# A change to a kernel

A Trainium2 kernel in raw Bass. Each change is traced through the code before it is run; then its result is given, and at the end why.

## The inputs

From the reference program:

~~~python
kernel_name = 'mk_gnn_ffn_d2_gnn_r8_7cca6f'
~~~

The reference program's inputs, by name, type and shape:

~~~text
x: float32 [1250, 1024]
src: int32 [21250]
dst: int32 [21250]
L0_gnn_W1: float32 [1024, 512]
L0_gnn_b1: float32 [512]
L0_gnn_Wg: float32 [4, 1024, 1]
L0_gnn_bg: float32 [4, 1]
L0_ffn_W: float32 [1024, 1024]
L0_ffn_Wp: float32 [256, 1024]
L0_ffn_bp: float32 [256]
L0_ffn_sim: float32 [256, 4]
L0_ffn_temp: float32 [1]
L0_ffn_Wd0: float32 [1, 1024]
L0_ffn_Wu0: float32 [1024, 1]
L0_ffn_Wd1: float32 [2, 1024]
L0_ffn_Wu1: float32 [1024, 2]
L0_ffn_Wd2: float32 [4, 1024]
L0_ffn_Wu2: float32 [1024, 4]
L0_ffn_Wd3: float32 [8, 1024]
L0_ffn_Wu3: float32 [1024, 8]
L1_gnn_W_self0: float32 [1024, 1024]
L1_gnn_W_neigh0: float32 [1024, 1024]
L1_gnn_b0: float32 [1024]
L1_gnn_W_self1: float32 [1024, 1024]
L1_gnn_W_neigh1: float32 [1024, 1024]
L1_gnn_b1: float32 [1024]
L1_ffn_router_w: float32 [8, 1024]
L1_ffn_w1: float32 [8, 1024, 512]
L1_ffn_b1: float32 [8, 512]
L1_ffn_w2: float32 [8, 512, 1024]
L1_ffn_b2: float32 [8, 1024]
~~~

## The kernel

This version passes the check below. Parts that the changes do not touch are left out, as marked.

~~~python
from contextlib import ExitStack, contextmanager
import concourse.bass as bass
from concourse import mybir
from concourse.alu_op_type import AluOpType as ALU
ACT = mybir.ActivationFunctionType
F32, F16, I32 = mybir.dt.float32, mybir.dt.float16, mybir.dt.int32
AX_X = mybir.AxisListType.X
NODES, D = 1250, 1024
NT, TP = 10, 128
NP = NT * TP
CC = 512
assert NP >= NODES + 2
P = 128
# ... lines 14 to 16 left out
EDGES, EP = 21250, 125
NCH = EDGES // EP
assert NCH * EP == EDGES
WIN = 50
NWIN = NODES // WIN
OHR = 2
GC = 5
NGR = NCH // GC
assert NGR * GC == NCH
HALF = 5 * TP
PROJ = 256
RANKS = (1, 2, 4, 8)
NR = sum(RANKS)
NE = 8
CAP = max(1, int(NODES * 2.0 / NE) + 1)
SLOT = -(-CAP // 3)
GS = 1024.0
EPS = 1e-5
SA, SW = 16.0, 256.0
UNSCALE = 1.0 / (SA * SW)
class Steps:
    def __init__(self, eng, sem):
        self.eng, self.sem, self.at, self.local = eng, sem, 0, 0
    def link(self, ins):
        ins.then_inc(self.sem, 1)
        self.at, self.local = self.at + 1, self.local + 1
        self.eng.wait_ge(self.sem, self.at)
    @contextmanager
    def loop(self, start, end, per):
        before, outer = self.at, self.local
        with self.eng.Fori(start, end) as i:
            self.at, self.local = before + (i - start) * per, 0
            yield i
            assert self.local == per, (self.local, per)
        self.at, self.local = before + (end - start) * per, outer + (end - start) * per
def tile_of(t, i):
    if isinstance(i, int):
        return t[:, i]
    v = t[:, bass.ds(i, 1)]
    names = "abc"[: len(v.shape) - 2]
    return v.rearrange(f"p o {' '.join(names)} -> p (o {names[0]}) {' '.join(names[1:])}" if names else "p o -> p o")
STEP = 3
CUTS = 2 ** STEP - 1
BITS = 30
LINKS = 14
PACK = 64
# ... lines 63 to 68 stand in the diff
    with loop(0, NT // 2 - 1, per) as r:
        stats(r + 1), tr(r, 1), ln(r + 1, 0), work(r, 0)
        tr(r + 1, 0), ln(r + 1, 1), work(r, 1)
    tr(NT // 2 - 1, 1), work(NT // 2 - 1, 0), work(NT // 2 - 1, 1)
def staged_late(loop, stats, tr, ln, steps, per=0):
    last = NT // 2 - 1
    def work(i, j, first=False):
        for step, lag in steps:
            if lag == 0:
                step(i, j)
            elif lag == -2:
                if not (isinstance(i, int) and i == last):
                    step(i + 1, j)
            elif not first:
                step(*((i, 0) if j == 1 else (i - 1, 1)))
    stats(0), ln(0, 0), ln(0, 1), tr(0, 0)
    stats(1), tr(0, 1), ln(1, 0), work(0, 0, True)
    with loop(0, last - 1, per) as r:
        tr(r + 1, 0), ln(r + 1, 1), work(r, 1)
        stats(r + 2), tr(r + 1, 1), ln(r + 2, 0), work(r + 1, 0)
    tr(last, 0), ln(last, 1), work(last - 1, 1)
    tr(last, 1), work(last, 0)
    work(last, 1)
    for step, lag in steps:
        if lag == 1:
            step(last, 1)
def chained(loop, steps, per=0, early=None):
    def at(i, j, t=None):
        for step, lag in steps:
            if t is None or 0 <= t - lag < NT:
                step(*((i, j) if lag == 0 else (i - 1, j) if lag == 2 else (i, 0) if j == 1 else (i - 1, 1)))
    at(0, 0, 0), at(0, 1, 1)
    if early:
        early()
    with loop(1, NT // 2, per) as r:
        at(r, 0), at(r, 1)
    at(NT // 2, 0, NT), at(NT // 2, 1, NT + 1)
def flow(loop, load, store, again):
    load(1, 0), load(1, 1), load(2, 0), store(0, 0)
    with loop(0, 2) as r:
        load(r + 2, 1), store(r, 1), again(r + 1, 0)
        load(r + 3, 0), store(r + 1, 0), again(r + 1, 1)
    load(4, 1), store(2, 1), again(3, 0)
    for i in (3, 4):
        store(i, 0), again(i, 1), store(i, 1)
        if i == 3:
# ... lines 115 to 119 left out
        load(r + 3, 1), store(r + 1, 0), again(r + 1, 1)
    store(2, 1), again(3, 0), store(3, 0), again(3, 1), store(3, 1), again(4, 0), ahead()
    store(4, 0), again(4, 1), store(4, 1)
def trailing(loop, work, tr, per=0):
    work(0, 0)
    with loop(0, NT // 2 - 1, per) as r:
        work(r, 1), tr(r, 0)
        work(r + 1, 0), tr(r, 1)
    work(NT // 2 - 1, 1), tr(NT // 2 - 1, 0), tr(NT // 2 - 1, 1)
def over_experts(loop, first, body, last, per=0):
    first()
    with loop(0, 2, per) as r:
        body(r, 0, 2)
        body(r, 1, 2)
    body(2, 0, 2)
    body(2, 1, 1)
    body(3, 0, 0)
    last(3, 1)
def after(i, j):
    return (i, 1) if j == 0 else (i + 1, 0)
def none(*_):
    pass
def build(nc, a):
    with ExitStack() as ctx:
        group = [ctx]
        def sb(name, shape, dt):
            return group[-1].enter_context(nc.sbuf_tensor(name, shape, dt))
        def sem(name):
            return ctx.enter_context(nc.semaphore(name))
        def sem2(name):
            return [sem(f"{name}{j}") for j in range(2)]
        def dram(name, shape, dt):
            return nc.dram_tensor(name, shape, dt).ap()
        x1_d = dram("x1_d", (NP, H), F32)
        xg_d = dram("xg_d", (NP, H), F32)
        out_d = nc.dram_tensor("out", (NP, D), F32, kind="ExternalOutput").ap()
        x2_d = dram("x2_d", (NP, D), F32)
        self_d = dram("self_d", (NP, D), F32)
        h_d = dram("h_d", (NP, 2 * D), F16)
        ps = ctx.enter_context(nc.psum_tensor("ps", [P, 8, 512], F32))
        def bank16(b):
            return ps[:, b, :].bitcast(F16)
        adj = sb("adj", [TP, NT, NP], F16)
        dinv_row = sb("dinv_row", [P, NP], F32)
        ident = sb("ident", [P, P], F32)
# ... lines 165 to 171 stand in the diff
        place = sb("place", [TP, NT, 2, 8], F32)
        tot = sb("tot", [TP, NT, 8], F32)
        posn = sb("posn", [TP, NT, 8], F32)
        sidx = sb("sidx", [SLOT, 2, 3], I32)
        thr = sb("thr", [TP, 5, 8], I32)
        nd = sb("nd", [TP, 3, 8], F32)
        bits = sb("bits", [TP, CUTS, 8], I32)
        low_bit = sb("low_bit", [TP, 8], I32)
        tri16 = sb("tri16", [TP, P], F16)
        tokg = sb("tokg", [TP, NT, 8, 4], F16)
        iota3 = sb("iota3", [TP, 3 * SLOT], F16)
        pads = sb("pads", [SLOT, 3], F32)
        eb1 = sb("eb1", [P, 8, 4], F32)
        lst = sb("lst", [SLOT, 2, 3, 4], F32)
        idx = sb("idx", [SLOT, 2, 3], I32)
        gate = sb("gate", [SLOT, 2, 3], F32)
        sgate = sb("sgate", [SLOT, 2, 3], F32)
        live = sb("live", [TP, 2], F32)
        pidx = sb("pidx", [P, 1], F32)
        bstat = sb("bstat", [TP, 2, 2, 6], F32)
        mv = sb("mv", [TP, 2, 2], F32)
        lnv = sb("lnv", [TP, 5, 2], F32)
        wa = sb("wa", [P, 2, KT, 1024], F16)
        gAL = ctx.enter_context(ExitStack())
        group.append(gAL)
        w1 = wa[:, 0, :, :].rearrange("p (s k) n -> p s (k n)", s=2).rearrange("p s (k n) -> p s k n", n=H)
        w1t = wa[:, 1, :, :].rearrange("p k n -> p (k n)").bitcast(F32).rearrange("p (k n) -> p k n", n=D)
# ... lines 199 to 205 stand in the diff
        bg = sb("bg", [TP, HOPS], F32)
        wg = sb("wg", [P, 4, 8], F32)
        mi = sb("mi", [P, 16], F32)
        gA = ExitStack()
        group.append(gA)
        w1f = sb("w1f", [P, 2, KT // 2, H], F32)
        b1 = sb("b1", [TP, H], F32)
        b1col = sb("b1col", [P, 4], F32)
        bw = sb("bw", [TP, 8], F32)
        v1 = sb("v1", [P, KT, 8], F32)
        v1s = sb("v1s", [P, KT, 16], F16)
        oh_x = sb("oh_x", [P, NGR, GC, P], F16)
        oh_s = oh_x[0:EP]
        xt = oh_x[:].rearrange("p g c n -> p (g c n)")[:, 0:2 * NT * D].bitcast(F32).rearrange("p (t n) -> p t n", n=D)
        dist = sb("dist", [EP, 2, GC, P], F16)
        bstat_a = sb("bstat_a", [TP, NT, 2, 6], F32)
        mv_a = sb("mv_a", [TP, NT, 2], F32)
        lnv_a = sb("lnv_a", [TP, 5, NT], F32)
        y = sb("y", [TP, 2, D], F32)
        yh = sb("yh", [TP, 2, D], F16)
        yl = sb("yl", [TP, 2, D], F16)
        yT = sb("yT", [P, 2, 2, KT, P], F16)
        pt = sb("pt", [TP, 2, 16], F32)
        src_i = sb("src_i", [EP, NCH], I32)
        dst_i = sb("dst_i", [EP, NCH], I32)
        rng_i = sb("rng_i", [NGR, GC * EP], I32)
        rng = w1f[0:NGR, 0].rearrange("p k n -> p (k n)")[:, 0:GC * EP]
        src_f = sb("src_f", [EP, NCH], F32)
        dst_f = sb("dst_f", [EP, NCH], F32)
        shi = sb("shi", [EP, NCH], F32)
        shw = sb("shw", [EP, NCH], F32)
        slo = sb("slo", [EP, NGR, GC], F32)
        code = sb("code", [EP, 2, NGR, GC], F32)
        ctmp = sb("ctmp", [EP, 2, NCH], F32)
        wneg = sb("wneg", [EP, 2], F32)
        io_i = sb("io_i", [P, 512], I32)
        iota128 = sb("iota128", [EP, P], F16)
        iotaw = sb("iotaw", [EP, NT * WIN], F16)
        winlo = sb("winlo", [P, NWIN], F32)
        winneg = sb("winneg", [P, NWIN], F32)
        grid = sb("grid", [P, 1], F32)
        cmm = sb("cmm", [NGR, 2], F32)
        wtmp = sb("wtmp", [NGR, 2, NWIN], F32)
        cand = sb("cand", [NGR, P], F32)
        rmin = sb("rmin", [P, 1], F32)
        rrow = sb("rrow", [1, P], F32)
        lohi_f = sb("lohi_f", [1, 2, NWIN], F32)
        lohi = sb("lohi", [1, NWIN], I32)
        oh_d = sb("oh_d", [EP, OHR, GC, NT * WIN], F16)
        zero16 = sb("zero16", [EP, NT * WIN], F16)
        dcol = sb("dcol", [TP, NT], F32)
        gA.close()
# ... lines 258 to 264 stand in the diff
        acur = sb("acur", [TP, NT], F32)
        bcur = sb("bcur", [TP, NT], F32)
        gp2 = gp[:].rearrange("p a b t n -> p a (b t) n")
        hopd = hop[:].rearrange("p a t h (d n) -> p a t (h d) n", n=P)
        th = sb("th", [TP, 2, HALF], F32)
        hm = sb("hm", [TP, 2, HALF], F32)
        xh = [gp[:, part, HOPS % 2].rearrange("p t n -> p (t n)").bitcast(F32).rearrange("p (t n) -> p t n", n=H)
              for part in range(2)]
        gL.close()
        group.pop()
        gAL.close()
        group.pop()
        gBE = ctx.enter_context(ExitStack())
        group.append(gBE)
        wb = sb("wb", [P, 2, KT, 1024], F16)
        gBC = ExitStack()
        group.append(gBC)
        tb = sb("tb", [P, 2, KT, NT, P], F16)
        cx = sb("cx", [P, 2, D], F32)
        cy = sb("cy", [TP, 1, D], F32)
        cr = sb("cr", [TP, 2, D], F32)
        bias = sb("bias", [TP, D], F32)
        btT = tb[:].rearrange("p a k t n -> p (a k t n)")[:, 0:4 * KT * P].rearrange("p (j a k n) -> p j a k n", j=2, a=2, n=P)
        wpf = tb[:].rearrange("p a k t n -> p (a k t n)")[:, 2 * 4 * KT * P:2 * 4 * KT * P + 2 * KT * (PROJ + NR)].bitcast(
            F32).rearrange("p (k n) -> p k n", k=KT)
        gB = ExitStack()
        group.append(gB)
        byh = sb("byh", [TP, 2, D], F16)
        byl = sb("byl", [TP, 2, D], F16)
        wp = sb("wp", [P, 2, KT, PROJ + NR], F16)
        bp = sb("bp", [TP, PROJ], F32)
        simn = sb("simn", [TP, 4, PROJ], F32)
        junk = sb("junk", [TP, PROJ], F32)
        q = sb("q", [TP, PROJ], F32)
        wu = sb("wu", [48, D], F32)
        wus = sb("wus", [48, D], F16)
        wul = sb("wul", [48, D], F16)
        masku = sb("masku", [48, 4], F32)
        zcat = sb("zcat", [TP, 2, 48], F16)
        zT = sb("zT", [48, P], F16)
        zr = sb("zr", [TP, 2, 16], F32)
        sml = sb("sml", [TP, 48], F32)
        sm4 = sb("sm4", [TP, 8, 4], F32)
        first4 = sb("first4", [TP, 4], F32)
        gB.close()
        group.pop()
# ... lines 311 to 355 left out
        class LN:
            def __init__(self, n, dmas=1, x=0, stats=0, ln=0, turns=0):
                self.dmas = dmas
                self.x0, self.r, self.n, self.m = x, stats, ln, turns
                self.mm, self.out = sem(f"s_{n}_mm"), sem(f"s_{n}_out")
# ... lines 361 to 372 left out
        s_dl, s_dex, s_sc, s_dc, s_rw, s_cm, s_cnt = (sem("s_" + n) for n in ("dl", "dex", "sc", "dc", "rw", "cm", "cnt"))
# ... lines 374 to 376 left out
        s_etr, s_eev, s_f1, s_f2, s_gelu, s_ehi, s_elo = (sem("s_" + n) for n in ("etr", "eev", "f1", "f2", "gelu", "ehi", "elo"))
        s_y, s_yg, s_scat, s_scd, s_wld, s_whi, s_wlo, s_b2 = (
            sem("s_y"), sem("s_yg"), sem("s_scat"), sem("s_scd"), sem2("s_wld"), sem("s_whi"), sem("s_wlo"), sem2("s_b2"))
        s_bc, s_bcc, s_wp, s_wpf, s_wf, s_ws0, s_wn0, s_ws1, s_wn1 = (sem("s_" + n) for n in ("bc", "bcc", "wp", "wpf", "wf", "ws0", "wn0", "ws1", "wn1"))
        s_pj, s_pjf, s_ss, s_nrm, s_lg, s_ex, s_zc, s_zt, s_ztc, s_bout = (
            sem("s_" + n) for n in ("pj", "pjf", "ss", "nrm", "lg", "ex", "zc", "zt", "ztc", "bout"))
# ... lines 383 to 385 left out
        s_edges, s_slo, s_ohs, s_cand, s_candT, s_rmin, s_row, s_lohi = (
            sem("s_" + n) for n in ("edges", "slo", "ohs", "cand", "candT", "rmin", "row", "lohi"))
        s_ohd, s_gfree, s_win, s_winev = sem("s_ohd"), sem("s_gfree"), sem("s_win"), sem("s_winev")
        s_deg, s_degi, s_dct, s_dis0, s_dis = (sem("s_" + n) for n in ("deg", "degi", "dct", "dis0", "dis"))
        s_hopz, s_gp, s_a, s_abc, s_arow = (sem("s_" + n) for n in ("hopz", "gp", "a", "abc", "arow"))
        s_gp0, s_prow, s_cols = sem("s_gp0"), sem("s_prow"), sem("s_cols")
        s_th, s_hm, s_hhi, s_hlo, s_half, s_gev, s_pmm, s_ghi = (
            sem("s_" + n) for n in ("th", "hm", "hhi", "hlo", "half", "gev", "pmm", "ghi"))
# ... lines 394 to 438 left out
        def transposes(pe, L, i, j, hi, lo):
# ... lines 440 to 442 left out
            for part, y_ in enumerate((hi, lo)):
                for k in range(KT):
                    ins = pe.transpose(bank16(part)[:, k * P:k * P + TP], y_[:, k * P:(k + 1) * P],
                                       ident16[0:TP, 0:TP])
            ins.then_inc(L.tr, 1)
        def evacuate(eng, copy, L, i, j, part, dst):
            t = 2 * i + j
            eng.wait_ge(L.tr, L.m + t + 1)
            copy(dst, bank16(part).rearrange("p (k n) -> p k n", n=P)[:, :, 0:TP]).then_inc(L.ev, 1)
        def group_range(eng, regs, w):
            both = eng.value_load(lohi[0:1, bass.ds(w, 1)], min_val=1, max_val=PACK * NGR)
            first, after_last = regs
            eng.reg_mov(first, both // PACK)
            eng.reg_mov(after_last, both % PACK)
            return eng.snap(first, min_val=0, max_val=NGR - 1), eng.snap(after_last, min_val=1, max_val=NGR)
        block = ctx.enter_context(nc.Block())
        @block.gpsimd
        def _(g):
            step = Steps(g, s_pool)
            link = step.link
            g.memset(one32[:], 1.0)
            g.memset(ones16[:], 1.0)
            g.memset(zero16[:], 0.0)
            g.memset(adj[:, :, NODES:NP], 0.0)
            g.memset(yT[:], 0.0)
            link(g.memset(ident[:], 0.0))
            link(g.affine_select(out=ident[:], in_=ident[:], compare_op=ALU.not_equal, fill=1.0, base=0,
                                 pattern=[[-1, P]], channel_multiplier=1))
            link(g.tensor_copy(ident16[:], ident[:]))
            link(g.iota(io_i[0:EP, 0:P], [[1, P]], base=0, channel_multiplier=0))
            link(g.tensor_copy(iota128[:], io_i[0:EP, 0:P]))
            link(g.iota(io_i[0:EP, 0:NT * WIN], [[CW, NT], [1, WIN]], base=1, channel_multiplier=0))
            link(g.tensor_copy(iotaw[:], io_i[0:EP, 0:NT * WIN]))
            link(g.iota(io_i[:, 0:NWIN], [[WIN, NWIN]], base=0, channel_multiplier=0))
            link(g.tensor_copy(winlo[:], io_i[:, 0:NWIN]))
            link(g.tensor_scalar(winneg[:], winlo[:], -1.0, None, ALU.mult))
            link(g.iota(io_i[:, 0:1], [[1, 1]], base=0, channel_multiplier=1))
            link(g.tensor_copy(pidx[:], io_i[:, 0:1]))
            link(g.tensor_copy(grid[:], pidx[:]))
            link(g.iota(io_i[0:TP, 0:NT], [[TP, NT]], base=0, channel_multiplier=1))
            for e in range(NE):
                ins = g.tensor_copy(tokg[:, :, e, 0], io_i[0:TP, 0:NT])
            link(ins)
            for c in range(3):
                link(g.iota(io_i[0:TP, 0:SLOT], [[1, SLOT]], base=c * SLOT + 1, channel_multiplier=0))
                link(g.tensor_copy(iota3[:, c * SLOT:(c + 1) * SLOT], io_i[0:TP, 0:SLOT]))
            g.memset(iota3[:, CAP:3 * SLOT], -5.0)
            link(g.memset(tri16[:], 1.0))
            link(g.affine_select(out=tri16[:], in_=tri16[:], compare_op=ALU.is_gt, fill=0.0, base=0,
                                 pattern=[[1, P]], channel_multiplier=-1))
            link(g.memset(pads[:], 0.0))
            link(g.iota(io_i[0:SLOT, 0:1], [[1, 1]], base=NODES - (CAP - 2 * SLOT), channel_multiplier=1))
            link(g.tensor_copy(pads[:, 2:3], io_i[0:SLOT, 0:1]))
            link(g.affine_select(out=pads[:, 2:3], in_=pads[:, 2:3], compare_op=ALU.is_ge, fill=0.0,
                                 base=-(CAP - 2 * SLOT), pattern=[[1, 1]], channel_multiplier=1))
            link(g.memset(live[:], 1.0))
# ... lines 499 to 505 stand in the diff
                def load(c, j):
                    g.dma_start(stage[:, j, 0:width], src(c)).then_inc(s_stage[j], 16)
                def split(c, j, u):
                    g.wait_ge(s_stage[j], 16 * u)
                    g.sem_inc(s_tick, 1)
                    st = stage[:, j, 0:width]
                    link(g.tensor_scalar(st, st, SW ** 0.5, SW ** 0.5, ALU.mult, ALU.mult))
                    link(g.tensor_copy(hi(c), st))
                    link(g.tensor_tensor(lo(c), st, hi(c), ALU.subtract))
                    g.sem_inc(done, 1)
                u0 = list(uses)
                load(0, 0), load(1, 1)
                with step.loop(0, n // 2 - 1, 6) as r:
                    for j in range(2):
                        split(2 * r + j, j, r + 1 + u0[j])
                        load(2 * r + 2 + j, j)
                for j in range(2):
                    split(n - 2 + j, j, n // 2 + u0[j])
                    uses[j] += n // 2
            def add_x(i, j):
                t = 2 * i + j
                g.wait_ge(A.out, t + 3)
                g.tensor_tensor(tile_of(xt, t)[:, 0:H], tile_of(xt, t)[:, 0:H], tile_of(gn, t), ALU.add).then_inc(s_A_add, 1)
            staged(lambda a_, b_, _: g.Fori(a_, b_), none, none, lambda i, j: ln_low(g, A, i, j, y, yh[:, j, :], yl[:, j, :]),
                   add_x)
            def codes(w, j):
                if not (isinstance(w, int) and w < 2):
                    g.wait_ge(s_win, w - 1)
                    g.sem_inc(s_tick, 1)
                link(g.tensor_copy(wneg[:, j:j + 1], winneg[0:EP, w:w + 1] if isinstance(w, int) else
                                   winneg[0:EP, bass.ds(w, 1)]))
                g.sem_inc(s_tick, 1)
                link(g.tensor_scalar(ctmp[:, j, :], dst_f[:], wneg[:, j:j + 1], -1.0, ALU.add, ALU.max))
                g.sem_inc(s_tick, 1)
                link(g.tensor_scalar(ctmp[:, j, :], ctmp[:, j, :], float(WIN), None, ALU.min))
                g.tensor_tensor(code[:, j].rearrange("p g c -> p (g c)"), ctmp[:, j, :], shw[:], ALU.add).then_inc(s_code, 1)
            g.wait_ge(s_shw, 1)
            codes(0, 0), codes(1, 1)
            with step.loop(1, NWIN // 2, 6) as r:
                codes(2 * r, 0), codes(2 * r + 1, 1)
            codes(NWIN - 1, 0)
            g.wait_ge(s_win, NWIN)
            for j in range(2):
                g.wait_ge(s_A_st[j], 16 * (NT // 2))
            g.sem_inc(s_hopz, 1)
# ... lines 551 to 572 left out
            for part in range(1, 4):
                link(g.tensor_copy(tokg[:, :, :, part], tot[:]))
                if part < 3:
                    link(g.tensor_tensor(tot[:], tot[:], tokg[:, :, :, part], ALU.subtract))
# ... lines 577 to 603 left out
        def _(sp):
# ... lines 605 to 637 left out
            for t, s_ in ((bp[:], a["bp"].partition_broadcast(TP)),
# ... lines 639 to 641 left out
                sp.dma_start(t, s_).then_inc(s_bc, 16)
# ... lines 643 to 743 left out
        def _(pe):
# ... lines 745 to 750 left out
            for k in range(4):
                ins = pe.matmul(ps[0:TP, 7, 0:8], b1col[:, k:k + 1].to_broadcast([P, TP]), wg[:, k, :],
# ... lines 753 to 757 left out
            def products(i, j):
# ... lines 759 to 762 left out
                for k in range(KT):
                    for part, ws in ((0, (0, 1)), (1, (0,))):
                        lhs = yT[:, j, part, k, :]
# ... lines 766 to 768 left out
                        width = 16 if part == 0 else 8
                        ins = pe.matmul(ps[:, 4 + j, 0:width], lhs, v1s[:, k, 0:width], start=(k == 0 and part == 0),
                                        stop=(k == KT - 1), skip_group_check=True)
# ... lines 772 to 775 left out
            pe.transpose(ps[0:P, 6, 0:NGR], cand[:], ident[0:NGR, 0:NGR]).then_inc(s_candT, 1)
            pe.wait_ge(s_rmin, 1)
            pe.matmul(ps[0:1, 7, 0:P], rmin[:, 0:1], ident[:], start=True, stop=True).then_inc(s_row, 1)
# ... lines 779 to 783 left out
            def windows(w0, w1_):
                with pe.Fori(w0, w1_) as w:
# ... lines 786 to 791 left out
                    with pe.Fori(lo, hi) as gr:
                        n = pe.snap(count, min_val=0, max_val=NGR * NWIN)
                        pe.wait_ge(s_ohd, n + 1)
                        for c in range(GC):
                            ins = pe.matmul(acc, tile_of(oh_s[:, :, c, :], gr), tile_of(oh_d[:, :, c, :], n % OHR),
                                            start=False, stop=False, skip_group_check=True)
                        ins.then_inc(s_gfree, 1)
                        pe.reg_add(count, count, 1)
                    pe.matmul(acc, zero16[:, 0:P], zero16[:], start=False, stop=True).then_inc(s_win, 1)
            def degrees(c):
                w_ = min(CC, NP - CC * c)
                for t in range(NT):
                    ins = pe.matmul(ps[:, 4 + c, 0:w_], ones16[0:TP, :], adj[:, t, CC * c:CC * c + w_],
                                    start=(t == 0), stop=(t == NT - 1))
                ins.then_inc(s_deg, 1)
            early = -(-2 * CC // WIN)
            windows(0, early + 2)
            pe.wait_ge(s_winev, early + 2)
            degrees(0), degrees(1)
            windows(early + 2, NWIN)
            pe.wait_ge(s_winev, NWIN + 2)
            degrees(2)
            pe.wait_ge(s_degi, 1)
            for t in range(NT):
                ins = pe.matmul(ps[0:TP, 3, t:t + 1], dinv_row[0:1, t * TP:(t + 1) * TP], one32[:], start=True, stop=True)
            ins.then_inc(s_dct, 1)
            def broadcast_a():
                for t in range(NT):
                    ins = pe.matmul(ps[0:TP, 5 + t // 4, (t % 4) * TP:(t % 4 + 1) * TP],
                                    acur[:, t:t + 1].to_broadcast([TP, TP]), ident[0:TP, 0:TP], start=True, stop=True)
                ins.then_inc(s_a, 1)
            def tile_hop(k, h, g, d, ring):
                if g == 0:
                    pe.wait_ge(s_gev, 10 * k + 5 * h + d + 1)
                for s_ in range(5 * g, 5 * g + 5):
                    wh, wl = (tile_of(hopd[:, part, s_, :, :], 5 * h + d) for part in range(2))
                    gh, gl = (tile_of(gp2[:, part], ring * NT + s_) for part in range(2))
                    acc = ps[:, d, :] if isinstance(d, int) else ps[:, bass.ds(d, 1), :].rearrange("p o n -> p (o n)")
                    pe.matmul(acc, wh, gh, start=(s_ == 0), stop=False, skip_group_check=True)
                    pe.matmul(acc, wh, gl, start=False, stop=False, skip_group_check=True)
                    ins = pe.matmul(acc, wl, gh, start=False, stop=(s_ == NT - 1), skip_group_check=True)
                if g == 1:
                    ins.then_inc(s_half, 1)
            def sources(k, h, g):
                pe.wait_ge(s_hlo, NT * (2 * k + h) + 5 * g + 7)
                pe.wait_ge(s_gp, 2 * k + g + 1)
                pe.sem_inc(s_tick, 1)
            def half_hop(k, h, ring):
                for g in range(2):
                    sources(k, h, g)
# ... lines 842 to 854 stand in the diff
                half_hop(k, 0, k % 2)
                pe.wait_ge(s_hlo, NT * (2 * k + 2) + 2)
                pe.sem_inc(s_tick, 1)
                chain()
# ... lines 859 to 866 stand in the diff
                pe.wait_ge(s_abc, k + 2)
                broadcast_a()
                with pe.Fori(3, 5) as d:
                    tile_hop(k, 1, 0, d, k % 2)
                sources(k, 1, 1)
                with pe.Fori(0, 5) as d:
                    tile_hop(k, 1, 1, d, k % 2)
            half_hop(HOPS - 1, 0, (HOPS - 1) % 2)
            half_hop(HOPS - 1, 1, (HOPS - 1) % 2)
            def wide(lhs, w, b, last=True):
                for k in range(KT):
                    for part, ws in ((0, (0, 1)), (1, (0,))):
                        for w_ in ws:
                            for c in range(2):
                                ins = pe.matmul(ps[:, b + c, :], lhs(part, k), w[:, w_, k, c * 512:(c + 1) * 512],
                                                start=(k == 0 and part == 0 and w_ == 0),
                                                stop=(last and k == KT - 1 and part == 1))
                return ins
            pe.wait_ge(s_wf, KT)
            pe.wait_ge(s_wp, 2)
            def ffn(i, j):
                t = 2 * i + j
                pe.wait_ge(B.ev, 2 * (B.m + t) + 4)
                pe.wait_ge(s_pjf, t + 1)
                n = 0
                for k in range(KT):
                    for part, w_ in ((0, 0), (0, 1), (1, 0)):
                        ins = pe.matmul(ps[:, 6, 0:PROJ + NR], btT[:, j, part, k, :], wp[:, w_, k, :],
                                        start=(n == 0), stop=(n == 3 * KT - 1))
                        n += 1
                ins.then_inc(s_pj, 1)
            def dense(i, j):
                t = 2 * i + j
                pe.wait_ge(B.out, t + 1)
                wide(lambda part, k: btT[:, j, part, k, :], wa, 2 + 2 * j, last=False)
            def turn_down(i, j):
                t = 2 * i + j
                pe.wait_ge(s_zc, t + 1)
                pe.sem_inc(s_tick, 1)
                pe.transpose(bank16(7)[0:48, 0:TP], zcat[:, j], ident16[0:TP, 0:TP]).then_inc(s_zt, 1)
            def up(i, j):
                t = 2 * i + j
                pe.wait_ge(s_bcc, 1)
                pe.wait_ge(s_ztc, t + 1)
                for c in range(2):
                    ins = pe.matmul(ps[:, 2 + 2 * j + c, :], zT[:], wus[:, c * 512:(c + 1) * 512], start=False, stop=True)
# ... lines 913 to 916 left out
            def own(S, w, i, j):
                t = 2 * i + j
                pe.wait_ge(S.out, t + 1)
                wide(lambda part, k: tile_of(tb[:, part, k], t), w, 2 + 2 * j).then_inc(S.mm, 1)
# ... lines 921 to 923 left out
            def means(l):
                for c in range(3):
                    w_ = min(CC, NP - CC * c)
                    with pe.Fori(0, KT // 2) as r:
                        for j in range(2):
                            f = 2 * r + j
                            pe.wait_ge(s_M_m, KT * (3 * l + c) + f + 1)
                            for s_ in range(NT):
                                for part in range(2):
                                    ins = pe.matmul(ps[:, 6 + j, 0:w_], nm[:, part, s_, bass.ds(f * P, P)],
                                                    adj[:, s_, CC * c:CC * c + w_], start=(s_ == 0 and part == 0),
                                                    stop=(s_ == NT - 1 and part == 1))
                            ins.then_inc(s_M_mm, 1)
            def neighbours(l, i, j):
                t = 2 * i + j
                pe.wait_ge(N[l].out, t + 1)
                wide(lambda part, k: tile_of(tb[:, part, k], t), wa, 2 + 2 * j).then_inc(N[l].mm, 1)
# ... lines 941 to 956 left out
            def route(i, j):
# ... lines 958 to 960 left out
                for k in range(KT):
                    pe.matmul(ps[:, 6 + j, 0:16], dyT[:, j, 0, k, :], rws[:, k, :], start=(k == 0), stop=(k == KT - 1),
                              skip_group_check=True)
                    ins = pe.matmul(ps[:, 6 + j, 0:8], dyT[:, j, 1, k, :], rws[:, k, 0:8], start=False, stop=(k == KT - 1),
                                    skip_group_check=True)
# ... lines 966 to 979 left out
            pe.matmul(ps[0:TP, 7, 0:NT * W2], tri16[:, 0:TP], marks_flat, start=True, stop=False, skip_group_check=True)
            for d in range(1, NT):
                pe.matmul(ps[0:TP, 7, d * W2:NT * W2], ones16[0:TP, 0:TP], marks_flat[:, 0:(NT - d) * W2],
                          start=False, stop=False, skip_group_check=True)
            equal = ps[0:TP, 7, 0:NT * W2].rearrange("p (t k n) -> p t k n", k=2, n=NE)[:, :, 1, :]
            for t in range(NT):
                ins = pe.matmul(equal, ones16[0:TP, 0:TP], marks[:, t, 0, :].unsqueeze(1).to_broadcast([TP, NT, NE]),
                                start=False, stop=(t == NT - 1), skip_group_check=True)
# ... lines 988 to 999 left out
            def turn(i, j):
# ... lines 1001 to 1005 left out
                for c in range(3):
                    if c:
                        pe.wait_ge(s_gelu, 4 * e + 2 * c)
                    for part in range(2):
                        for k in range(KT):
                            ins = pe.transpose(bank16(2 * c + part)[:, k * P:k * P + SLOT],
                                               gx[:, j, c, part * D + k * P:part * D + (k + 1) * P], ident16[0:SLOT, 0:SLOT])
                    ins.then_inc(s_etr, 1)
            def ffn1(i, j):
# ... lines 1015 to 1017 left out
                for h in range(4):
                    pe.wait_ge(s_gelu, 4 * e + h + 1)
                    for k in range(KT):
                        for w_, part in ((0, 0), (0, 1), (1, 0)):
                            ins = pe.matmul(ps[:, 2 + h, 0:3 * SLOT], w1b[:, j, w_, k * H + h * P:k * H + (h + 1) * P],
                                            tkT[:, j, part, k, :], start=(k == 0 and w_ == 0 and part == 0),
                                            stop=(k == KT - 1 and w_ == 1))
                    ins.then_inc(s_f1, 1)
            def ffn2(i, j):
# ... lines 1027 to 1029 left out
                for c in range(3):
                    for o in range(2):
                        pe.wait_ge(s_y, 6 * e + 2 * c + o + 1)
                        for h in range(4):
                            for part, w_ in ((0, 0), (0, 1), (1, 0)):
                                ins = pe.matmul(ps[0:SLOT, 6 + o, :], hT[:, part, h, c * SLOT:(c + 1) * SLOT],
                                                w2b[:, j, w_, h * D + o * 512:h * D + (o + 1) * 512],
                                                start=(h == 0 and part == 0 and w_ == 0), stop=(h == 3 and part == 1))
# ... lines 1038 to 1051 left out
        def _(s):
# ... lines 1053 to 1088 left out
            def copy_arow(k):
                s.wait_ge(s_a, k + 1)
                for c in range(3):
                    w_ = min(CC, NP - CC * c)
                    ins = s.activation(arow[:, CC * c:CC * c + w_], ps[0:TP, 5 + c, 0:w_], ACT.Copy)
# ... lines 1094 to 1228 left out
        def _(v):
# ... lines 1230 to 1244 left out
            for c in range(2):
                v.wait_ge(s_w1h, c + 1)
                hi, lo = (w1[:, part, c * KT // 2:(c + 1) * KT // 2, :] for part in range(2))
# ... lines 1248 to 1332 left out
            v.tensor_scalar(dsc[:], dis[:], 1.0 / (2 * SA), None, ALU.mult)
            link(v.tensor_scalar(dis16[:], dis[:], SA, None, ALU.mult))
            v.sem_inc(s_gp0, 1)
            def split_products():
                link(v.tensor_tensor(pnew[:], pcol[:], dis16[:].unsqueeze(2).to_broadcast([TP, NT, 8]), ALU.mult))
                link(v.tensor_copy(pp[:, :, 0:8], pnew[:]))
                link(v.tensor_tensor(pp[:, :, 8:16], pnew[:], pp[:, :, 0:8], ALU.subtract))
            def columns(k):
                v.tensor_copy(acur[:], pcol[:, :, bass.ds(k, 1)].rearrange("p t o -> p (t o)"))
                v.tensor_scalar(bcur[:], pcol[:, :, bass.ds(k + HOPS, 1)].rearrange("p t o -> p (t o)"),
                                bg[:, bass.ds(k, 1)], None, ALU.add).then_inc(s_abc, 1)
            def hop_half(k, h):
                with v.Fori(0, NT // 2) as r:
                    for j in range(2):
                        n = NT * (2 * k + h) + 2 * r + j
                        v.wait_ge(s_th, n + 1)
                        v.wait_ge(s_hhi, n + 1)
                        v.wait_ge(s_hlo, n + 1)
                        v.scalar_tensor_tensor(hm[:, j, :], tile_of(adj[:, :, h * HALF:(h + 1) * HALF], 2 * r + j), 2.0,
                                               th[:, j, :], ALU.mult, ALU.mult).then_inc(s_hm, 1)
                    for j in range(2):
                        n = NT * (2 * k + h) + 2 * r + j
                        v.wait_ge(s_hhi, n + 3)
                        v.tensor_tensor(tile_of(hop[:, 1, :, h, :], 2 * r + j).rearrange("p (d n) -> p d n", n=P)[:, :, 0:TP],
                                        hm[:, j, :].rearrange("p (d n) -> p d n", n=TP),
                                        tile_of(hop[:, 0, :, h, :], 2 * r + j).rearrange("p (d n) -> p d n", n=P)[:, :, 0:TP],
                                        ALU.subtract).then_inc(s_hlo, 1)
            def new_features(k, h, ring, split=True):
                for d in range(5):
                    t = 5 * h + d
                    v.wait_ge(s_half, 10 * k + t + 6)
                    v.scalar_tensor_tensor(gn[:, t, :], ps[0:TP, d, :], dsc[:, t:t + 1], gn[:, t, :],
                                           ALU.mult, ALU.add).then_inc(s_gev, 1)
                    if split:
                        v.wait_ge(s_ghi, 10 * (k + 1) + t + 1)
                        ins = v.scalar_tensor_tensor(tile_of(gp2[:, 1], ring * NT + t), gn[:, t, :], dis16[:, t:t + 1],
                                                     tile_of(gp2[:, 0], ring * NT + t), ALU.mult, ALU.subtract)
                if split:
                    ins.then_inc(s_gp, 1)
            v.sem_inc(s_gev, 5)
            v.sem_inc(s_hm, 2)
            v.sem_inc(s_hhi, 2)
            v.sem_inc(s_hlo, 2)
            columns(0)
            v.wait_ge(s_hopz, 1)
            def first_features(g_):
                for t in range(5 * g_, 5 * g_ + 5):
                    v.wait_ge(s_ghi, t + 1)
                    ins = v.scalar_tensor_tensor(gp2[:, 1, t, :], gn[:, t, :], dis16[:, t:t + 1], gp2[:, 0, t, :],
                                                 ALU.mult, ALU.subtract)
                ins.then_inc(s_gp, 1)
            first_features(0), hop_half(0, 0), first_features(1), split_products()
            link(v.reciprocal(dinv_row[:], dinv_row[:]))
# ... lines 1386 to 1395 stand in the diff
                split_products()
                v.sem_inc(s_tick, 1)
                hop_half(k + 1, 0)
                new_features(k, 1, (k + 1) % 2)
            hop_half(HOPS - 1, 1)
            for h in range(2):
                new_features(HOPS - 1, h, 0, False)
                v.wait_ge(s_xgl[h], 16)
                v.wait_ge(s_gev, 10 * (HOPS - 1) + 5 * h + 10)
                v.tensor_tensor(xh[h], xh[h], gn[:, 5 * h:5 * h + 5, :], ALU.add).then_inc(s_gn, 1)
            v.wait_ge(s_xg[0], 16)
            v.sem_inc(B.out, 2), v.sem_inc(s_pjf, 1)
            def constants():
                v.memset(zT[:], 0.0)
                v.memset(zcat[:], 0.0)
                link(v.memset(wus[:], 0.0))
                v.wait_ge(s_bc, 96)
                NW = 3 * NR
                v.tensor_scalar(masku[:, 2:3], pidx[0:48, :], float(NR), None, ALU.is_ge)
                link(v.tensor_scalar(masku[:, 3:4], pidx[0:48, :], float(2 * NR), None, ALU.is_lt))
                link(v.tensor_tensor(masku[:, 0:1], masku[:, 2:3], masku[:, 3:4], ALU.mult))
                v.tensor_scalar(masku[:, 1:2], masku[:, 0:1], -1.0, 1.0, ALU.mult, ALU.add)
                link(v.tensor_scalar(wu[0:NW, :], wu[0:NW, :], SW, None, ALU.mult))
                link(v.tensor_copy(wus[0:NW, :], wu[0:NW, :]))
                link(v.tensor_tensor(wul[0:NW, :], wu[0:NW, :], wus[0:NW, :], ALU.subtract))
                link(v.tensor_scalar(wul[0:NW, :], wul[0:NW, :], masku[0:NW, 0:1], None, ALU.mult))
                link(v.scalar_tensor_tensor(wus[0:NW, :], wus[0:NW, :], masku[0:NW, 1:2], wul[0:NW, :], ALU.mult, ALU.add))
                v.sem_inc(s_bcc, 1)
                for e in range(4):
                    link(v.tensor_tensor_reduce(junk[:], simn[:, e, :], simn[:, e, :], 1.0, 0.0, ALU.mult, ALU.add, sml[:, e:e + 1]))
                link(v.tensor_scalar(sml[:, 8:9], sml[:, 40:41], LOGIT_MAX, None, ALU.min))
                v.sem_inc(s_ss, 1)
                v.wait_ge(s_nrm, 1)
                link(v.tensor_scalar(sml[:, 4:8], sml[:, 4:8], 1e-12, None, ALU.max))
                link(v.reciprocal(sml[:, 20:24], sml[:, 4:8]))
                link(v.tensor_scalar(sml[:, 24:28], sml[:, 20:24], sml[:, 9:10], None, ALU.mult))
                for e in range(4):
                    ins = v.tensor_scalar(simn[:, e, :], simn[:, e, :], sml[:, 24 + e:25 + e], None, ALU.mult)
                    v.memset(first4[:, e:e + 1], float(4 - e))
                link(ins)
            def low_b(i, j):
                if isinstance(i, int) and (i, j) == (0, 0):
                    v.wait_ge(s_xg[1], 16)
                ln_low(v, B, i, j, cy, byh[:, j, :], byl[:, j, :])
                if isinstance(i, int) and (i, j) == (0, 1):
                    v.wait_ge(s_wp, 1)
                    v.scalar_tensor_tensor(wp[:, 1], wpf, SW, wp[:, 0], ALU.mult, ALU.subtract).then_inc(s_wp, 1)
# ... lines 1443 to 1467 left out
            def gate_b3(i, j):
# ... lines 1469 to 1478 left out
                for e, rank in enumerate(RANKS):
# ... lines 1480 to 1527 left out
            def means(l):
                for c in range(3):
                    nt = min(4, NT - 4 * c)
                    w_ = nt * TP
                    with v.Fori(0, KT // 2) as r:
                        for j in range(2):
# ... lines 1534 to 1537 left out
                            v.tensor_tensor(cx[:, j, 0:w_], ps[:, 6 + j, 0:w_], dinv_row[:, CC * c:CC * c + w_],
                                            ALU.mult).then_inc(s_M_m, 1)
                        for j in range(2):
                            n = KT * (3 * l + c) + 2 * r + j
                            v.wait_ge(s_M_hi, n + 3)
                            v.tensor_tensor(tile_of(tb[:, 1, :, 4 * c:4 * c + nt, :], 2 * r + j)[:, :, 0:TP],
                                            cx[:, j, 0:w_].rearrange("p (t n) -> p t n", n=TP),
# ... lines 1545 to 1615 left out
            def per_expert(x_):
                return x_.unsqueeze(1).to_broadcast([TP, NT, NE])
# ... lines 1618 to 1625 left out
            with step.loop(0, BITS // STEP, 7) as b:
                link(v.tensor_tensor(cuts[:], thr[:, 0, :].unsqueeze(1).to_broadcast([TP, CUTS, NE]), bits[:], ALU.bitwise_or))
                v.tensor_tensor(at_least[:], sc[:].unsqueeze(2).to_broadcast([TP, NT, CUTS, NE]),
                                cuts[:].bitcast(F32).unsqueeze(1).to_broadcast([TP, NT, CUTS, NE]), ALU.is_ge).then_inc(s_cm, 1)
# ... lines 1630 to 1740 left out
~~~

## The check

Each version is built for the chip and then run in the instruction-level simulator with its race detector on. The run must end, and the outputs must be finite and agree with the reference within bounds. A version can fail by a data race, a semaphore race, a deadlock, NaN or inf, wrong values, a read of memory that it has not written, or a refusal by the build. The simulator fills memory that was never written with NaN and refuses most reads of bytes that still belong to an earlier tile.

## Change 1, to the kernel above

~~~diff
--- before.py
+++ after.py
@@ -63,6 +63,7 @@
 CW = WIN + 2
 assert NT * CW < 2048 and NGR < PACK
 BY_DVE = 12
+ROWS = ((0, 3), (3, 2), (5, 3), (8, 2))
 LOGIT_MAX = 4.605170185988092
 def staged(loop, stats, tr, ln, work, per=0):
     stats(0), ln(0, 0), ln(0, 1), tr(0, 0)
@@ -165,7 +166,7 @@
         ident16 = sb("ident16", [P, P], F16)
         ones16 = sb("ones16", [P, P], F16)
         one32 = sb("one32", [1, 1], F32)
-        sel = sb("sel", [16, 8], F32)
+        sel = sb("sel", [P, 8], F32)
         stage = sb("stage", [P, 2, 1024], F32)
         sc = sb("sc", [TP, NT, 8], F32)
         marks = sb("marks", [TP, NT, 2, 8], F16)
@@ -199,7 +200,7 @@
         gn = sb("gn", [TP, NT, H], F32)
         pcol = sb("pcol", [TP, NT, 8], F32)
         pnew = sb("pnew", [TP, NT, 8], F32)
-        pp = sb("pp", [TP, NT, 16], F16)
+        pp = sb("pp", [TP, NT, 32], F16)
         dis = sb("dis", [TP, NT], F32)
         dis16 = sb("dis16", [TP, NT], F32)
         dsc = sb("dsc", [TP, NT], F32)
@@ -258,7 +259,7 @@
         group.pop()
         gL = ExitStack()
         group.append(gL)
-        prow = sb("prow", [16, NT * P], F32)
+        prow = sb("prow", [P, 3 * P], F32)
         hop = sb("hop", [TP, 2, NT, 2, 5 * P], F16)
         gp = sb("gp", [TP, 2, 2, NT, H], F16)
         arow = sb("arow", [TP, NP], F32)
@@ -499,7 +500,11 @@
             link(g.affine_select(out=live[:, 0:1], in_=live[:, 0:1], compare_op=ALU.is_gt, fill=0.0,
                                  base=NODES - (NT - 1) * TP, pattern=[[0, 1]], channel_multiplier=-1))
             link(g.tensor_scalar(live[:, 1:2], live[:, 0:1], 1.0, None, ALU.subtract))
-            link(g.tensor_tensor(sel[:], ident[0:16, 0:8], ident[0:16, 8:16], ALU.add))
+            g.memset(pp[:, :, 16:32], 0.0)
+            link(g.tensor_tensor(sel[:], ident[:, 0:8], ident[:, 8:16], ALU.add))
+            for q in range(1, 4):
+                link(g.tensor_tensor(sel[:], sel[:], ident[:, 32 * q:32 * q + 8], ALU.add))
+                link(g.tensor_tensor(sel[:], sel[:], ident[:, 32 * q + 8:32 * q + 16], ALU.add))
             g.sem_inc(s_const, 1)
             uses = [0, 0]
             def convert(src, n, width, hi, lo, done):
@@ -842,13 +847,14 @@
                     with pe.Fori(0, 5) as d:
                         tile_hop(k, h, g, d, ring)
             def chain():
-                for t0, n in ((0, 4), (4, 1), (5, 3), (8, 2)):
-                    for s_ in range(NT):
-                        for part, w_ in ((0, 16), (1, 8)):
-                            ins = pe.matmul(ps[0:w_, 5 + t0 // 4, (t0 % 4) * P:(t0 % 4 + n) * P], pp[:, s_, 0:w_],
+                for s_ in range(NT):
+                    for part, w_ in ((0, 32), (1, 8)):
+                        for q, (t0, n) in enumerate(ROWS):
+                            ins = pe.matmul(ps[32 * q:32 * q + w_, 5, 0:n * P], pp[:, s_, 0:w_],
                                             hopd[:, part, s_, t0:t0 + n, :], start=(s_ == 0 and part == 0),
-                                            stop=(s_ == NT - 1), skip_group_check=True)
-                ins.then_inc(s_pmm, 1)
+                                            stop=(s_ == NT - 1), skip_group_check=True, tile_position=(0, 32 * q))
+                            if s_ == NT - 1 and part == 1:
+                                ins.then_inc(s_pmm, 1)
             pe.wait_ge(s_abc, 1)
             broadcast_a()
             with pe.Fori(0, HOPS - 1) as k:
@@ -859,8 +865,10 @@
                 sources(k, 1, 0)
                 tile_hop(k, 1, 0, 0, k % 2)
                 pe.wait_ge(s_prow, k + 1)
-                for t in range(NT):
-                    ins = pe.matmul(ps[0:TP, 5, 8 * t:8 * t + 8], prow[:, t * P:t * P + TP], sel[:], start=True, stop=True)
+                for q, (t0, n) in enumerate(ROWS):
+                    for t in range(n):
+                        ins = pe.matmul(ps[0:TP, 6, 8 * (t0 + t):8 * (t0 + t) + 8], prow[32 * q:32 * q + 16, t * P:t * P + TP],
+                                        sel[32 * q:32 * q + 16, :], start=True, stop=True, tile_position=(32 * q, 0))
                 ins.then_inc(s_cols, 1)
                 with pe.Fori(1, 3) as d:
                     tile_hop(k, 1, 0, d, k % 2)
@@ -1386,10 +1394,10 @@
             with step.loop(0, HOPS - 1, 5) as k:
                 hop_half(k, 1)
                 new_features(k, 0, (k + 1) % 2)
-                v.wait_ge(s_pmm, k + 1)
-                v.tensor_copy(prow[:], ps[0:16, 5:8, :].rearrange("p b n -> p (b n)")[:, 0:NT * P]).then_inc(s_prow, 1)
+                v.wait_ge(s_pmm, 4 * k + 4)
+                v.tensor_copy(prow[:], ps[:, 5, 0:3 * P]).then_inc(s_prow, 1)
                 v.wait_ge(s_cols, k + 1)
-                link(v.tensor_tensor(pnew[:], ps[0:TP, 5, 0:8 * NT].rearrange("p (t n) -> p t n", n=8),
+                link(v.tensor_tensor(pnew[:], ps[0:TP, 6, 0:8 * NT].rearrange("p (t n) -> p t n", n=8),
                                      dsc[:].unsqueeze(2).to_broadcast([TP, NT, 8]), ALU.mult))
                 link(v.tensor_tensor(pcol[:], pcol[:], pnew[:], ALU.add))
                 columns(k + 1)
~~~

### Trace

1. The hunks in order.
- `ROWS = ((0, 3), (3, 2), (5, 3), (8, 2))`: a new constant, four groups of destination tiles.
- `sel` grows from [16, 8] to [128, 8] fp32.
- `pp` grows from [128, 10, 16] to [128, 10, 32] fp16.
- `prow` changes from [16, 1280] to [128, 384] fp32.
- GpSimd gains a memset of `pp[:, :, 16:32]` and seven linked adds that build `sel` from `ident`.
- `chain()` now writes bank 5 only, in four column tiles, and increments `s_pmm` four times.
- The `sel` matmuls move from bank 5 to bank 6 and use four row tiles. `s_cols` is unchanged.
- VectorE waits `s_pmm >= 4k+4`, copies `ps[:, 5, 0:384]` and reads the columns from bank 6.

2. Space. `pp` gains 320 bytes per partition. `prow` drops from 5120 to 1536 bytes. `sel` stays at 32 bytes per partition. No pressure arises here.

3. Contents of `sel`. The first add gives 1 at (p, p) for p < 8 and at (p, p-8) for 8 <= p < 16. For q = 1, `ident[:, 32:40]` sets rows 32..39 and `ident[:, 40:48]` sets rows 40..47. For q = 3 the columns are 96..104 and 104..112, inside 128. So `sel[32q:32q+16]` holds the old 16x8 pattern in every quadrant. Each add is wrapped in `link`, which waits on `s_pool`, so the in-place chain is ordered. All operands start at partition 0. These links are outside any `step.loop`, so no `per` count changes.

4. The memset of `pp[:, :, 16:32]`. Is it complete before TensorE reads `pp[:, s_, 0:32]`? It carries no increment of its own. The next instruction, `link(g.tensor_tensor(sel...))`, does, and `s_const` follows the last link. The Trainium skill, GPSIMD Engine Reference, states that each Q7 core serves its own 16 partitions and moves to the next instruction only after its share of the current one, and that completion needs all eight cores. The linked add covers all 128 partitions, so its completion follows the memset on every core. TensorE's wait on `s_const` is left out. A later printed path exists: `g.sem_inc(s_hopz, 1)`, `v.wait_ge(s_hopz, 1)`, then the `s_hlo` increments that `chain()` waits for. `pp` is allocated outside `gA`, so it aliases nothing at memset time. VectorE's `split_products` writes only columns 0:16, which are disjoint from the memset.

5. `chain()` shapes. For q = 0 the output is `ps[0:32, 5, 0:384]` with tiles 0..2; q = 1 is `ps[32:64, 5, 0:256]` with tiles 3..4; q = 2 is `ps[64:96, 5, 0:384]` with tiles 5..7; q = 3 is `ps[96:128, 5, 0:256]` with tiles 8..9. No group straddles the h boundary at tile 5 of `hopd`. All widths are at most 512. `tile_position=(0, 32q)` matches the output's start partition, and the operands start at partition 0.

6. Accumulation. `start` is true for s_ = 0, part 0, once per q. The Trainium skill, PSUM — Partial Sum Buffer, says such a matmul clears the bits of the bank only in the quadrants it writes, and that groups in different quadrants of one bank are independent. So the four groups do not disturb each other. Part 0 writes 32 partitions: rows 0:8 are pp_hi·hop_hi, rows 8:16 are pp_lo·hop_hi, rows 16:32 are zero. Part 1 adds pp_hi·hop_lo to rows 0:8. This is the old sum.

7. `s_pmm`. The increments fire at s_ = 9, part 1, for q = 0..3, four per trip. At k = 0 the wait is 4, at k = 1 it is 8, and at the last trip k = HOPS-2 it is 4(HOPS-1). Each value is reached only by the fourth increment of that trip's `chain()`. The next `chain()` needs `s_hlo` counts that VectorE produces after the copy. The wait is unambiguous and cannot stall.

8. The copy `ps[:, 5, 0:3 * P]`. Who wrote `ps[32:64, 5, 256:384]` and `ps[96:128, 5, 256:384]`, which `chain()` skips? `broadcast_a` writes `ps[0:128, 5, (t%4)*128...]` for t = 0..3, all 512 columns, before the loop and in every trip, under the same name `ps`. The bytes are written and finite. They land in `prow[32:64, 256:384]` and `prow[96:128, 256:384]`, and q = 1 and q = 3 read only t = 0, 1, columns 0:256. The stale values go nowhere.

9. Bank 5 and bank 6 against ScalarE's `copy_arow`, which reads banks 5..7. `chain()` follows `s_hlo >= 10(2k+2)+2`, all of VectorE's h = 1 work, which waits on `s_th`. The ScalarE lines that produce `s_th` after `copy_arow` are left out. The changed code narrows the banks `chain()` touches from 5..7 to 5. The bank 6 writes follow `s_prow >= k+1`, later than the point where the old `chain()` wrote bank 6. The next `broadcast_a` overwrites bank 6 only after `s_abc >= k+2`, incremented in `columns(k + 1)`, which comes after the linked read of `ps[0:TP, 6, 0:80]`. That read is closed by `v.wait_ge(s_cols, k + 1)`.

10. Values of the `sel` matmuls. q = 0 writes columns 0:8, 8:16 and 16:24; q = 1 writes 24:32 and 32:40; q = 2 writes 40:64; q = 3 writes 64:80. All 80 columns are written, each with `start=True, stop=True`. The operands `prow[32q:32q+16]` and `sel[32q:32q+16]` start at partition 32q, matching `tile_position=(32q, 0)`.

11. Bank use of the `sel` matmuls. Do they collide? The last matmul of q = 0 is row tile (0, 0) writing `ps[0:128, 6, 16:24]`. The next instruction is row tile (32, 0) writing `ps[0:128, 6, 24:32]`. Both cover the same bank and the same four quadrants. No wait stands between them; the only semaphore operation is `ins.then_inc(s_cols, 1)` after the tenth. The PSUM page also states that different row tiles cannot access one bank at the same time, that software must synchronize them, and that two such writes into one bank and quadrant raise the collision error at four or more fp32 columns. Here each matmul writes 8. The Trainium skill, TensorE: Matmul & The Clock Gate, says matmuls start and end in program order but that different row groups run concurrently, a few nanoseconds apart. Program order therefore does not separate them. The same holds at q = 1 to 2 and q = 2 to 3. The old code used partitions 0:16 throughout, a single row tile. This is an unordered bank conflict, first met at k = 0.

12. Weighing. Shapes, tile positions, counts and values close in steps 3 to 10, and no printed line gives the build a reason to refuse. The column tiles in `chain()` use disjoint quadrants and are sound. The one open fault is step 11, which is present on every schedule at the first trip of the hop loop. The forecast is a failure as a PSUM bank conflict in bank 6 between row tiles 0 and 32.

Verdict before the run: it fails with a data race (chance of passing: 30 in 100).

### Result

The version failed with a data race.

~~~text
PsumBankConflict: PSUM bank conflict (core 0): PE WRITE(ps) and the earlier PE WRITE(ps) both use PSUM bank 6, partitions 0-31, and nothing orders them: the earlier instruction is PE instruction #1236 and engine PE is only synchronized with PE instructions through #1218. PSUM collision: two Tensor Engine matmuls from different row tiles (stationary operands at SBUF partitions 0 and 32, tiling mode 32x128) write the same PSUM bank quadrant (partitions 0-127 and 0-127) without ordering. The PE array runs different row tiles of one tiling mode concurrently; on trn2 this is NRT error 1004 (PSUM_COLLISION) at 4 or more fp32 columns per matmul and silently wrong sums at 1-2 columns.
Prior Instruction I-2855 :  PE Matmult out=[dt.float32@ps_set+3088:[[4096, 128], [1, 8]]] in=[dt.float32@sel_set:[[8, 16], [1, 8]], dt.float32@prow_set+256:[[384, 16], [1, 128]]] start_tensor_calc=True stop_tensor_calc=True tile_size=(32, 128) tile_position=(0, 0) 
Current Instruction I-2856 :  PE Matmult out=[dt.float32@ps_set+3096:[[4096, 128], [1, 8]]] in=[dt.float32@sel_set+256:[[8, 16], [1, 8]], dt.float32@prow_set+12288:[[384, 16], [1, 128]]] start_tensor_calc=True stop_tensor_calc=True tile_size=(32, 128) tile_position=(32, 0) 
~~~

## Trying a fix

Step 11 found it: I-2855 is the last q = 0 matmul (tile_position (0, 0), offset 3088), I-2856 the first of q = 1 (position (32, 0), offset 3096). Both write bank 6, and PE is synchronized only through #1218, before #1236. Each change of row tile between these groups needs a completion wait or an explicit drain.

~~~diff
--- before.py
+++ after.py
@@ -867,8 +867,10 @@
                 pe.wait_ge(s_prow, k + 1)
                 for q, (t0, n) in enumerate(ROWS):
+                    if q:
+                        pe.wait_ge(s_cols, 4 * k + q)
                     for t in range(n):
                         ins = pe.matmul(ps[0:TP, 6, 8 * (t0 + t):8 * (t0 + t) + 8], prow[32 * q:32 * q + 16, t * P:t * P + TP],
                                         sel[32 * q:32 * q + 16, :], start=True, stop=True, tile_position=(32 * q, 0))
-                ins.then_inc(s_cols, 1)
+                    ins.then_inc(s_cols, 1)
                 with pe.Fori(1, 3) as d:
                     tile_hop(k, 1, 0, d, k % 2)
@@ -1397,5 +1399,5 @@
                 v.wait_ge(s_pmm, 4 * k + 4)
                 v.tensor_copy(prow[:], ps[:, 5, 0:3 * P]).then_inc(s_prow, 1)
-                v.wait_ge(s_cols, k + 1)
+                v.wait_ge(s_cols, 4 * k + 4)
                 link(v.tensor_tensor(pnew[:], ps[0:TP, 6, 0:8 * NT].rearrange("p (t n) -> p t n", n=8),
                                      dsc[:].unsqueeze(2).to_broadcast([TP, NT, 8]), ALU.mult))
~~~

Each group's last matmul now increments s_cols, and the next group waits for 4k+1, 4k+2 or 4k+3, which closes all three row-tile boundaries. VectorE waits for 4k+4. The next trip's increments follow s_prow >= k+2, issued after that wait, so no count is ambiguous and PE waits only on its own earlier matmuls. No space is added. The residual risk is a second fault hidden behind the first, or a left-out use of s_cols. Chance of passing: 87 in 100.

The patched version passed the check.

The run confirms that waits on `s_cols` between the groups, with VectorE waiting for `4 * k + 4`, clear the check; the patched version was not run on a chip. The patch cures the fault: each row tile starts after the previous one has completed. It keeps the four row tiles and gives up their overlap at three boundaries. The waits at q = 2 and q = 3 were not tested alone.

## Why change 1 failed

The two pages cited in step 11 give the rule: the TensorE page says that different row tiles run concurrently, and the PSUM page says that software must keep them off one bank quadrant at the same time. Disjoint columns do not help. A chip would be harmed, since the PSUM page reports error 1004 at four or more fp32 columns and these matmuls write 8.

The trace in hindsight. Step 11 decided it and named the reported pair.

Step 4 left TensorE's wait on `s_const` unseen and used the printed `s_hopz` path. Step 9 rested on left-out ScalarE lines and on where the old `chain()` wrote bank 6. The patched version keeps the memset followed by a linked add, the `prow` copy and bank 6, so those doubts close for the simulator only. The conflicts at q = 1 to 2 and q = 2 to 3 follow from the same rule, but the message does not show them, and no run left them open alone.

To carry over. When a change gives matmuls different row values in `tile_position`, list the PSUM bank and quadrants each one writes. Different row tiles of one tiling mode on one bank quadrant need a wait or an explicit drain between them, or separate banks, even at disjoint columns.
